# A change to a kernel

A Trainium2 kernel in Tile for eight cores. Each change is traced through the code before it is run; then its result is given, and at the end why.

## The inputs

From the reference program:

~~~python
kernel_name = 'mk_prb_d1_jaxref_r4_e0f608'
~~~

The reference program's inputs, by name, type and shape, before any split over the cores:

~~~text
L0_attn_x: bfloat16 [2, 2048, 512]
L0_attn_qkv_w: bfloat16 [1536, 512]
L0_attn_qkv_norm_w: bfloat16 [512]
L0_attn_proj_w: bfloat16 [512, 512]
L0_attn_proj_norm_w: bfloat16 [512]
L0_attn_norm_w: bfloat16 [512]
L0_attn_s: bfloat16 [16]
L0_ffn_w_gate: bfloat16 [512, 8]
L0_ffn_w_gate_up: bfloat16 [8, 512, 512]
L0_ffn_w_down: bfloat16 [8, 256, 512]
L0_ffn_w_sh_gate_up: bfloat16 [512, 2048]
L0_ffn_w_sh_down: bfloat16 [1024, 512]
~~~

## The kernel

This version passes the check below. Parts that the changes do not touch are left out, as marked.

~~~python
import numpy as np
from concourse import mybir, bass
from concourse.libnrt import ArmIdentity
from concourse.kernels.custom_comms.operand import get_peer_info
BF = mybir.dt.bfloat16
F32 = mybir.dt.float32
U32 = mybir.dt.uint32
U16 = mybir.dt.uint16
A = mybir.AluOpType
AF = mybir.ActivationFunctionType
X = mybir.AxisListType.X
ET = mybir.EngineType
C0, C1, C2 = 128, 64, 320
CAP = 8 * (C0 + C1)
EPS32 = float(np.finfo(np.float32).eps)
# ... lines 16 to 18 left out
def kernel(tc, ins, outs):
# ... lines 20 to 23 left out
    V, S, P, T = nc.vector, nc.scalar, nc.gpsimd, nc.tensor
# ... lines 25 to 32 left out
    with contextlib.ExitStack() as es:
        cp = es.enter_context(tc.sbuf_pool(name="const", bufs=1))
        wk = es.enter_context(tc.sbuf_pool(name="work", bufs=2))
        ps = es.enter_context(tc.psum_pool(name="ps", bufs=8))
        def bank(dt=F32, cols=512):
            t = ps.tile([128, cols], dt, name="pb")
            return t
        xt = [cp.tile([128, 512], BF, name=f"x{i}") for i in range(4)]
        for i in range(4):
            (nc.sync if i % 2 == 0 else nc.scalar).dma_start(out=xt[i][:], in_=x[0, i * 128:(i + 1) * 128, :])
        wg = cp.tile([128, 4, 8], BF, name="wg")
        nc.scalar.dma_start(out=wg[:], in_=ins["L0_ffn_w_gate"].rearrange("(k p) e -> p k e", p=128))
        sbf = cp.tile([128, 16], BF, name="sbf")
        nc.scalar.dma_start(out=sbf[:], in_=ins["L0_attn_s"][None, :].to_broadcast([128, 16]))
        wsg = [cp.tile([128, 2, 4, 512], BF, name=f"wsg{i}", tag=f"ev{i}") for i in range(2)]
        shg = ins["L0_ffn_w_sh_gate_up"].rearrange("(k p) f -> p k f", p=128)
        qn = cp.tile([128, 12, 512], BF, name="qn", tag="ev2")
        pn = cp.tile([128, 4, 512], BF, name="pn", tag="s2")
# ... lines 51 to 60 stand in the diff
        nc.sync.dma_start(out=ptab[:], in_=tabd[bass.ds(pid, 1), :].to_broadcast([128, 16]))
        nrm = cp.tile([128, 3, 4], BF, name="nrm")
        for n, key in enumerate(("L0_attn_qkv_norm_w", "L0_attn_norm_w", "L0_attn_proj_norm_w")):
            nc.sync.dma_start(out=nrm[:, n, :], in_=ins[key].rearrange("(k p) -> p k", p=128),
                                allow_slow_non_contiguous=True)
        nc.sync.dma_start(out=pn[:], in_=ins["L0_attn_proj_w"].rearrange("(o p) i -> p o i", p=128))
        xg = tc.dram_tile([4096, 512], BF, name="xg")
        eo = tc.dram_tile([4096, 512], BF, name="eo")
        zero = cp.tile([128, 512], BF, name="zero", tag="s3")
        V.memset(zero[:], 0.0)
        nc.sync.dma_start(out=xg[0:CAP, :].rearrange("(n p) c -> p n c", p=128),
                          in_=zero[:].unsqueeze(1).to_broadcast([128, CAP // 128, 512]))
# ... lines 73 to 75 left out
        wsd = cp.tile([128, 8, 512], BF, name="wsd")
        for e in range(8):
            nc.sync.dma_start(out=weg[e], in_=ins["L0_ffn_w_gate_up"][e].rearrange("(k p) f -> p k f", p=128))
        for e in range(8):
            nc.sync.dma_start(out=wed[e][:], in_=ins["L0_ffn_w_down"][e].rearrange("(k p) f -> p k f", p=128))
        nc.sync.dma_start(out=wsd[:], in_=ins["L0_ffn_w_sh_down"].rearrange("(k p) f -> p k f", p=128))
        ones_b = cp.tile([128, 128], BF, name="ones_b")
        V.memset(ones_b[:], 1.0)
# ... lines 84 to 89 stand in the diff
        P.iota(diff[:], pattern=[[1, 128]], base=0, channel_multiplier=-1, allow_small_or_imprecise_dtypes=True)
        iota8 = cp.tile([128, 8], F32, name="iota8")
        P.iota(iota8[:], pattern=[[1, 8]], base=0, channel_multiplier=0, allow_small_or_imprecise_dtypes=True)
        iota_t = cp.tile([128, 128], F32, name="iota_t")
        P.iota(iota_t[:], pattern=[[1, 128]], base=0, channel_multiplier=0, allow_small_or_imprecise_dtypes=True)
        rev = cp.tile([128, 1], F32, name="rev")
        P.iota(rev[:], pattern=[[0, 1]], base=128, channel_multiplier=-1, allow_small_or_imprecise_dtypes=True)
        utri = cp.tile([128, 128], BF, name="utri")
        P.affine_select(out=utri[:], in_=ones_b[:], pattern=[[1, 128]], compare_op=A.is_gt,
# ... lines 99 to 113 stand in the diff
        xn = cp.tile([128, 4, 512], BF, name="xn", tag="xn")
        for i in range(4):
            pt = bank(BF, 512)
            for k in range(4):
                T.transpose(pt[:, k * 128:(k + 1) * 128], xt[i][:, k * 128:(k + 1) * 128], ident[:])
            S.copy(out=xT[:, :, i * 128:(i + 1) * 128], in_=pt[:].rearrange("p (k t) -> p k t", k=4))
        for i in range(4):
            V.tensor_scalar(out=xn[:, i, :], in0=xt[i][:], scalar1=rstd[:, i:i + 1], scalar2=nmr[:, i:i + 1],
                            op0=A.mult, op1=A.add)
            pt = bank(BF, 512)
            for k in range(4):
                T.transpose(pt[:, k * 128:(k + 1) * 128], xn[:, i, k * 128:(k + 1) * 128], ident[:])
            V.tensor_copy(out=xnT[:, :, i * 128:(i + 1) * 128], in_=pt[:].rearrange("p (k t) -> p k t", k=4))
        pr = bank()
        for i in range(4):
            for k in range(4):
                T.matmul(pr[:, i * 8:(i + 1) * 8], lhsT=xT[:, k, i * 128:(i + 1) * 128], rhs=wg[:, k, :],
                         start=(k == 0), stop=(k == 3))
        prc = bank()
        for k in range(4):
            T.matmul(prc[:, 0:8], lhsT=ones_b[:], rhs=wg[:, k, :], start=(k == 0), stop=(k == 3))
        wgs = cp.tile([128, 8], F32, name="wgs")
        S.copy(out=wgs[:], in_=prc[:, 0:8])
        lg = cp.tile([128, 4, 8], F32, name="lg")
        mx = cp.tile([128, 4, 8], F32, name="mx")
        mi = cp.tile([128, 4, 8], U32, name="mi")
        mif = cp.tile([128, 4, 2], F32, name="mif")
        for i in range(4):
            t1 = wk.tile([128, 8], F32, name="t1")
            V.tensor_scalar(out=t1[:], in0=wgs[:], scalar1=nmr[:, i:i + 1], scalar2=None, op0=A.mult)
            V.scalar_tensor_tensor(out=lg[:, i, :], in0=pr[:, i * 8:(i + 1) * 8], scalar=rstd[:, i:i + 1],
# ... lines 145 to 150 stand in the diff
        sel = cp.tile([128, 4, 8], BF, name="sel")
        V.tensor_tensor(out=sel[:], in0=oh[:, :, 0, :], in1=oh[:, :, 1, :], op=A.add)
        selc = cp.tile([128, 5, 8], BF, name="selc")
        V.memset(selc[:, 0, :], 0.0)
        for i in range(4):
            V.tensor_tensor(out=selc[:, i + 1, :], in0=selc[:, i, :], in1=sel[:, i, :], op=A.add)
        prk = bank()
        T.matmul(prk[:, 0:32], lhsT=utri[:], rhs=sel[:].rearrange("p i e -> p (i e)"), start=True, stop=False)
        T.matmul(prk[:, 0:32], lhsT=ones_b[:], rhs=selc[:, 0:4, :].rearrange("p i e -> p (i e)"), start=False, stop=True)
        T.matmul(prk[:, 32:40], lhsT=ones_b[:], rhs=selc[:, 4, :], start=True, stop=True)
        steps = cp.tile([128, 3, 8], F32, name="steps")
        V.tensor_scalar(out=steps[:, 0, :], in0=iota8[:], scalar1=float(C0), scalar2=None, op0=A.mult)
        V.tensor_scalar(out=steps[:, 1, :], in0=iota8[:], scalar1=float(C1 - C0), scalar2=float(8 * C0 - C0), op0=A.mult, op1=A.add)
        V.tensor_scalar(out=steps[:, 2, :], in0=iota8[:], scalar1=float(C2 - C1), scalar2=float(8 * C1 - C1), op0=A.mult, op1=A.add)
# ... lines 165 to 167 left out
        def stp(n):
            return steps[:, n, :].unsqueeze(1).to_broadcast([128, 4, 8])
        V.tensor_tensor(out=rk[:], in0=rv, in1=stp(0), op=A.add)
        V.scalar_tensor_tensor(out=rr[:], in0=rv, scalar=float(C0), in1=stp(1), op0=A.is_ge, op1=A.mult)
        V.tensor_tensor(out=rk[:], in0=rk[:], in1=rr[:], op=A.add)
        V.scalar_tensor_tensor(out=rr[:], in0=rv, scalar=float(C0 + C1), in1=stp(2), op0=A.is_ge, op1=A.mult)
        V.tensor_tensor(out=rk[:], in0=rk[:], in1=rr[:], op=A.add)
        V.tensor_tensor(out=oh[:], in0=oh[:], in1=rk[:].unsqueeze(2).to_broadcast([128, 4, 2, 8]), op=A.mult)
        posf = cp.tile([128, 4, 2], F32, name="posf")
        V.tensor_reduce(out=posf[:], in_=oh[:], axis=X, op=A.add)
        pos = cp.tile([128, 8], U32, name="pos")
        V.tensor_copy(out=pos[:], in_=posf[:].rearrange("p i n -> p (i n)"))
        posc = cp.tile([128, 8], U32, name="posc")
        V.tensor_scalar(out=posc[:], in0=posf[:].rearrange("p i n -> p (i n)"), scalar1=float(CAP - 1), scalar2=None, op0=A.min)
        cmax = cp.tile([128, 1], F32, name="cmax")
        V.tensor_reduce(out=cmax[:], in_=prk[:, 32:40], axis=X, op=A.max)
        ovf = cp.tile([128, 1], U32, name="ovf")
        V.tensor_scalar(out=ovf[:], in0=cmax[:], scalar1=float(C0 + C1), scalar2=None, op0=A.is_gt)
        scat = []
        for i in range(4):
            for n in range(2):
                b = P.indirect_dma_start(out=xg[:, :], out_offset=bass.IndirectOffsetOnAxis(ap=pos[:, 2 * i + n:2 * i + n + 1], axis=0),
                                         in_=xn[:, i, :], in_offset=None)
# ... lines 191 to 229 stand in the diff
        S.activation(out=th[:], in_=dl[:], func=AF.Tanh, scale=0.5)
        w12 = cp.tile([128, 2, 4], F32, name="w12")
        P.tensor_scalar(out=w12[:, 0, :], in0=th[:], scalar1=0.5, scalar2=0.5, op0=A.mult, op1=A.add)
        P.tensor_scalar(out=w12[:, 1, :], in0=th[:], scalar1=-0.5, scalar2=0.5, op0=A.mult, op1=A.add)
        nrmf = cp.tile([128, 3, 4], F32, name="nrmf")
        P.tensor_copy(out=nrmf[:], in_=nrm[:])
        npw = cp.tile([128, 4], F32, name="npw")
        P.tensor_tensor(out=npw[:], in0=nrmf[:, 1, :], in1=nrmf[:, 2, :], op=A.mult)
        nrm2 = cp.tile([128, 4, 2], BF, name="nrm2")
        P.memset(nrm2[:], 1.0)
        P.tensor_tensor(out=nrm2[:, :, 1], in0=nrmf[:, 1, :], in1=nrmf[:, 1, :], op=A.mult)
        for k in range(4):
            V.tensor_scalar(out=hT[:, k, :], in0=xnT[:, k, :], scalar1=nrmf[:, 0, k:k + 1], scalar2=None, op0=A.mult)
        csq = cp.tile([128, 4], F32, name="csq")
        V.tensor_tensor(out=csq[:], in0=rstd[:], in1=rstd[:], op=A.mult)
# ... lines 245 to 300 stand in the diff
        kl = cp.tile([128, 4, 512], BF, name="kl", tag="s3")
        for g in range(4):
            pq = bank()
            for k in range(4):
                T.matmul(pq[:], lhsT=qT_w[:, k, 512 + g * 128:512 + (g + 1) * 128], rhs=hT[:, k, :],
                         start=(k == 0), stop=(k == 3))
            S.copy(out=kT[:, g, :], in_=pq[:])
        for i in range(4):
            pv = bank()
            for k in range(4):
                T.matmul(pv[:], lhsT=hT[:, k, i * 128:(i + 1) * 128], rhs=qT_w[:, k, 1024:1536],
                         start=(k == 0), stop=(k == 3))
            S.activation(out=vn[:, i, :], in_=pv[:], func=AF.Copy, scale=csq[:, i:i + 1])
        Lst = cp.tile([128, 5, 4, 32], F32, name="Lst")
        P.memset(Lst[:, 0, :, :], 0.0)
        for i in range(4):
            pt = bank(BF, 512)
            for g in range(4):
                T.transpose(pt[:, g * 128:(g + 1) * 128], kT[:, g, i * 128:(i + 1) * 128], ident[:])
# ... lines 320 to 325 stand in the diff
                         rhs=vn[:, i, g * 128:(g + 1) * 128], start=True, stop=True)
            tmp = wk.tile([128, 4, 32], F32, name="tmp")
            V.tensor_tensor(out=tmp[:], in0=Lst[:, i, :, :], in1=lamn(1).unsqueeze(2).to_broadcast([128, 4, 32]), op=A.mult)
            for j in range(4):
                sl = slice(32 * j, 32 * j + 32)
                V.tensor_tensor(out=Lst[sl, i + 1, :, :], in0=tmp[sl, :, :],
                                in1=pk[sl, :].rearrange("p (g c) -> p g c", g=4)[:, :, 32 * j:32 * j + 32], op=A.add)
        Fst = cp.tile([128, 128], F32, name="Fst")
        V.tensor_copy(out=Fst[:], in_=Lst[:, 4, :, :].rearrange("p g e -> p (g e)"))
        Sall = cp.tile([128, 8, 128], F32, name="Sall")
        inv = {ArmIdentity(k, n=128).logical: ArmIdentity(k, n=128).pa for k in range(128)}
# ... lines 337 to 352 stand in the diff
            return b
        stores = []
        def expert_pair(p):
            xm = wk.tile([128, 2, 512], BF, name="xm")
            xo = wk.tile([128, 512], BF, name="xo")
            after_scatter(nc.sync.dma_start(out=xm[:], in_=xg[2 * p * C0:(2 * p + 2) * C0, :].rearrange("(e s) c -> s e c", e=2)))
            after_scatter(nc.sync.dma_start(out=xo[:], in_=xg[8 * C0 + 2 * p * C1:8 * C0 + (2 * p + 2) * C1, :]))
            xgT = wk.tile([128, 4, 2, C0 + C1], BF, name="xgT")
            pt = bank(BF, 1024)
            for k in range(4):
                for e in range(2):
                    T.transpose(pt[:, (2 * k + e) * 128:(2 * k + e + 1) * 128], xm[:, e, k * 128:(k + 1) * 128], ident[:])
            S.copy(out=xgT[:, :, :, 0:C0], in_=pt[:].rearrange("p (k e s) -> p k e s", k=4, e=2))
            pt = bank(BF, 512)
            for k in range(4):
                T.transpose(pt[:, k * 128:(k + 1) * 128], xo[:, k * 128:(k + 1) * 128], ident[:])
            V.tensor_copy(out=xgT[:, :, :, C0:C0 + C1], in_=pt[:].rearrange("p (k e s) -> p k e s", k=4, e=2))
            act = wk.tile([128, 2, 2, C0 + C1], BF, name="act")
            for e in range(2):
                pg, pu = bank(), bank()
                for f in range(2):
                    for k in range(4):
                        T.matmul(pg[:, f * 192:(f + 1) * 192], lhsT=weg[2 * p + e][:, k, f * 128:(f + 1) * 128],
                                 rhs=xgT[:, k, e, :], start=(k == 0), stop=(k == 3))
                for f in range(2):
                    for k in range(4):
                        T.matmul(pu[:, f * 192:(f + 1) * 192], lhsT=weg[2 * p + e][:, k, 256 + f * 128:256 + (f + 1) * 128],
                                 rhs=xgT[:, k, e, :], start=(k == 0), stop=(k == 3))
                sg = wk.tile([128, 2, 192], BF, name="sge")
                S.activation(out=sg[:], in_=pg[:, 0:384].rearrange("p (f s) -> p f s", f=2), func=AF.Silu)
                V.tensor_tensor(out=act[:, e, :, :], in0=sg[:], in1=pu[:, 0:384].rearrange("p (f s) -> p f s", f=2), op=A.mult)
            em = wk.tile([128, 2, 512], BF, name="em")
            for e in range(2):
                po = bank()
                for f in range(2):
                    T.matmul(po[:], lhsT=act[:, e, f, 0:C0], rhs=wed[2 * p + e][:, f, :], start=(f == 0), stop=(f == 1))
                if e == 0:
                    S.copy(out=em[:, e, :], in_=po[:])
                else:
                    V.tensor_copy(out=em[:, e, :], in_=po[:])
            stores.append(nc.sync.dma_start(out=eo[2 * p * C0:(2 * p + 2) * C0, :].rearrange("(e s) c -> s e c", e=2), in_=em[:]))
            po = bank()
            for e in range(2):
                for f in range(2):
                    T.matmul(po[64 * e:64 * e + 64, :], lhsT=act[:, e, f, C0:C0 + C1], rhs=wed[2 * p + e][:, f, :],
                             start=(f == 0), stop=(f == 1), skip_group_check=True)
            eov = wk.tile([128, 512], BF, name="eov", bufs=1)
            S.copy(out=eov[:], in_=po[:])
            stores.append(nc.sync.dma_start(out=eo[8 * C0 + 2 * p * C1:8 * C0 + (2 * p + 2) * C1, :], in_=eov[:]))
        Sin = cp.tile([128, 4, 32], F32, name="Sin")
        oTw = cp.tile([128, 4, 512], BF, name="oTw", tag="s1")
        osq = cp.tile([128, 4, 512], BF, name="osq", tag="s2")
        sbds = [cp.tile([128, 4, 128], BF, name=f"sbd{i}") for i in range(2)]
        for t in sbds:
            P.memset(t[:], 0.0)
        def attn_in():
            sm = cp.tile([128, 8, 4, 32], F32, name="sm", tag="s3")
            V.tensor_tensor(out=sm[:], in0=Sall[:].rearrange("p r (g e) -> p r g e", g=4),
# ... lines 411 to 424 stand in the diff
                for j in range(4):
                    sl = slice(32 * j, 32 * j + 32)
                    T.matmul(pbs[j][:, g * 128:(g + 1) * 128], lhsT=kT[sl, g, tk], rhs=qT[sl, g, tk],
# ... lines 428 to 435 stand in the diff
                         start=(g == 0), stop=False, skip_group_check=True)
            for g in range(4):
                for j in range(4):
                    h = 4 * g + j
                    T.matmul(po[32 * j:32 * j + 32, g * 128:(g + 1) * 128], lhsT=vn[:, i, h * 32:(h + 1) * 32],
                             rhs=pts[j][:, g, :], start=False, stop=(g == 3), skip_group_check=True)
# ... lines 442 to 499 stand in the diff
            for i in range(4):
                V.tensor_scalar(out=fb[:, 10, :], in0=xt[i][:], scalar1=rstd[:, i:i + 1], scalar2=nmr[:, i:i + 1],
                                op0=A.mult, op1=A.add)
                pt = bank(BF, 512)
                for k in range(4):
                    T.transpose(pt[:, k * 128:(k + 1) * 128], fb[:, 10, k * 128:(k + 1) * 128], ident[:])
                V.tensor_copy(out=fb[:, 0:4, i * 128:(i + 1) * 128], in_=pt[:].rearrange("p (k t) -> p k t", k=4))
                V.tensor_copy(out=acct[:, i, :], in_=xt[i][:])
            for e in range(8):
                cb = wk.tile([128, 4], F32, name="cb", bufs=1)
                ca = wk.tile([128, 4], F32, name="ca", bufs=1)
                for n, c in ((0, cb), (1, ca)):
                    V.tensor_scalar(out=c[:], in0=mif[:, :, n], scalar1=float(e), scalar2=None, op0=A.is_equal)
                    V.tensor_tensor(out=c[:], in0=c[:], in1=w12[:, n, :], op=A.mult)
                V.tensor_tensor(out=cb[:], in0=cb[:], in1=ca[:], op=A.add)
                nc.sync.dma_start(out=fb[:, 4:8, :], in_=ins["L0_ffn_w_gate_up"][e].rearrange("(k p) f -> p k f", p=128))
                nc.sync.dma_start(out=fb[:, 8:10, :], in_=ins["L0_ffn_w_down"][e].rearrange("(k p) f -> p k f", p=128))
                for f in range(2):
                    pg, pu = bank(), bank()
                    for k in range(4):
                        T.matmul(pg[:], lhsT=fb[:, 4 + k, f * 128:(f + 1) * 128], rhs=fb[:, k, :], start=(k == 0), stop=(k == 3))
                    for k in range(4):
                        T.matmul(pu[:], lhsT=fb[:, 4 + k, 256 + f * 128:256 + (f + 1) * 128], rhs=fb[:, k, :],
                                 start=(k == 0), stop=(k == 3))
                    S.activation(out=fb[:, 10 + f, :], in_=pg[:], func=AF.Silu)
                    V.tensor_tensor(out=fb[:, 10 + f, :], in0=fb[:, 10 + f, :], in1=pu[:], op=A.mult)
                for i in range(4):
                    po = bank()
                    for f in range(2):
                        T.matmul(po[:], lhsT=fb[:, 10 + f, i * 128:(i + 1) * 128], rhs=fb[:, 8 + f, :],
                                 start=(f == 0), stop=(f == 1))
                    V.scalar_tensor_tensor(out=acct[:, i, :], in0=po[:], scalar=cb[:, i:i + 1], in1=acct[:, i, :],
# ... lines 532 to 546 stand in the diff
                peer = get_peer_info(arm.pa, dst)
                cc.remote_dma(every[i][:, r, :], fin, remote_sem=cc.sems[i], pid=peer.peer_pid,
                              routing_id=peer.peer_routing_id, dma_engine_mask=peer.peer_dma_mask)
                if r == 0:
                    tot = sum(bin(get_peer_info(inv[arm.logical + q], dst).peer_dma_mask).count("1") for q in range(8))
                    cc.wait_inc(cc.sems[i], tot, acquire=[every[i][:]])
                    nc.sync.dma_start(out=arms_out[i], in_=every[i][:])
~~~

## The check

Each version is built for the chip and then run in the instruction-level simulator with its race detector on. The run must end, and the outputs must be finite and agree with the reference within bounds. A version can fail by a data race, a semaphore race, a deadlock, NaN or inf, wrong values, a read of memory that it has not written, or a refusal by the build. The simulator fills memory that was never written with NaN and refuses most reads of bytes that still belong to an earlier tile. Tile gives a tile its slot at its first write; tiles of one tag take their slots in the order in which the code first writes them, while other ready work may be reordered; a deadlock over slots is found when the kernel is built. The race detector takes semaphore waits and drains, with what follows from them, as order. Queue order serves between TensorE's matmuls and transposes, except in the row-tile case below; on another engine it does not order a compute instruction's write after an earlier compute instruction's read, whatever the distance. It also counts as data races, when nothing orders them, two engines on one PSUM bank and 32-partition quadrant, reads included; two matmuls from different row tiles of one tiling mode into one bank and quadrant; and two Pool instructions in which different Q7 cores both read or both write the same 16 partitions, the cores being counted from each operand's start partition. A wait on an engine's compute instruction covers its earlier compute instructions. Most reads of SBUF or PSUM bytes last written under another tensor's name are refused, padding included.

## Change 1, to the kernel above

~~~diff
--- before.py
+++ after.py
@@ -51,10 +51,10 @@
         qv = ins["L0_attn_qkv_w"].rearrange("(o p) i -> p o i", p=128)
         def ld_wsg(i):
             nc.sync.dma_start(out=wsg[i % 2][:, i // 2], in_=shg[:, :, i * 512:(i + 1) * 512])
+        for h in (1, 2, 0):
+            nc.sync.dma_start(out=qn[:, h * 4:(h + 1) * 4, :], in_=qv[:, h * 4:(h + 1) * 4, :])
         ld_wsg(0)
         ld_wsg(2)
-        for h in range(2):
-            nc.sync.dma_start(out=qn[:, h * 6:(h + 1) * 6, :], in_=qv[:, h * 6:(h + 1) * 6, :])
         ld_wsg(1)
         ld_wsg(3)
         ptab = cp.tile([128, 16], F32, name="ptab")
@@ -84,6 +84,8 @@
         ident = cp.tile([128, 128], BF, name="ident")
         P.affine_select(out=ident[:], in_=ones_b[:], pattern=[[-1, 128]], compare_op=A.is_equal,
                         fill=0.0, base=0, channel_multiplier=1)
+        ones_f = cp.tile([128, 128], F32, name="ones_f")
+        V.memset(ones_f[:], 1.0)
         neghalf = cp.tile([128, 4], F32, name="neghalf")
         V.memset(neghalf[:], -0.5)
         diff = cp.tile([128, 128], F32, name="diff")
@@ -99,15 +101,17 @@
                         fill=0.0, base=0, channel_multiplier=-1)
         st = cp.tile([128, 4, 6], F32, name="st")
         mv = cp.tile([128, 4, 2], F32, name="mv")
-        for i in range(4):
-            V.bn_stats(out=st[:, i, :], in_=xt[i][:])
-            V.bn_aggr(out=mv[:, i, :], in_=st[:, i, :])
         ve = cp.tile([128, 4], F32, name="ve")
-        V.tensor_scalar(out=ve[:], in0=mv[:, :, 1], scalar1=1e-5, scalar2=None, op0=A.add)
         rstd = cp.tile([128, 4], F32, name="rstd")
-        P.tensor_tensor(out=rstd[:], in0=ve[:], in1=neghalf[:], op=A.pow)
         nmr = cp.tile([128, 4], F32, name="nmr")
-        V.scalar_tensor_tensor(out=nmr[:], in0=mv[:, :, 0], scalar=-1.0, in1=rstd[:], op0=A.mult, op1=A.mult)
+        for h in range(2):
+            sl = slice(2 * h, 2 * h + 2)
+            for i in (2 * h, 2 * h + 1):
+                V.bn_stats(out=st[:, i, :], in_=xt[i][:])
+                V.bn_aggr(out=mv[:, i, :], in_=st[:, i, :])
+            V.tensor_scalar(out=ve[:, sl], in0=mv[:, sl, 1], scalar1=1e-5, scalar2=None, op0=A.add)
+            P.tensor_tensor(out=rstd[:, sl], in0=ve[:, sl], in1=neghalf[:, sl], op=A.pow)
+            V.scalar_tensor_tensor(out=nmr[:, sl], in0=mv[:, sl, 0], scalar=-1.0, in1=rstd[:, sl], op0=A.mult, op1=A.mult)
         xT = cp.tile([128, 4, 512], BF, name="xT", tag="s1")
         xh = cp.tile([128, 2, 4, 512], BF, name="xh", tag="xh")
         xnT, hT = xh[:, 0], xh[:, 1]
@@ -145,6 +149,90 @@
                                    in1=t1[:], op0=A.mult, op1=A.add)
             V.max_with_indices(out_max=mx[:, i, :], out_indices=mi[:, i, :], in_=lg[:, i, :])
         V.tensor_copy(out=mif[:], in_=mi[:, :, 0:2])
+        wm = cp.tile([128, 2], F32, name="wm")
+        thr = cp.tile([128, 4], F32, name="thr")
+        qT_w = cp.tile([128, 4, 1536], BF, name="qT_w", tag="qT_w")
+        pT_w = cp.tile([128, 4, 512], BF, name="pT_w", tag="xn")
+        asum = cp.tile([128, 8], F32, name="asum")
+        def quant_in(src, no, dst, col, order, on_v):
+            for m, o in enumerate(order):
+                sl = src[:, o:o + 2, :].rearrange("p o i -> p (o i)")
+                pt = bank(BF, 1024)
+                for k in range(4):
+                    for oo in range(2):
+                        T.transpose(pt[:, (k * 2 + oo) * 128:(k * 2 + oo + 1) * 128], src[:, o + oo, k * 128:(k + 1) * 128], ident[:])
+                ptv = pt[:].rearrange("p (k c) -> p k c", k=4)
+                if m in on_v:
+                    S.copy(out=dst[:, :, o * 128:(o + 2) * 128], in_=ptv)
+                    V.tensor_reduce(out=asum[:, col + m:col + m + 1], in_=sl, axis=X, op=A.add, apply_absolute_value=True)
+                else:
+                    V.tensor_copy(out=dst[:, :, o * 128:(o + 2) * 128], in_=ptv)
+                    scr = wk.tile([128, 1024], BF, name="tb", bufs=1)
+                    S.activation(out=scr[:], in_=sl, func=AF.Abs, accum_out=asum[:, col + m:col + m + 1])
+        def quant_mean(n, no, col):
+            asm = cp.tile([128, 1], F32, name=f"asm{n}")
+            V.tensor_reduce(out=asm[:], in_=asum[:, col:col + no // 2], axis=X, op=A.add)
+            pm = bank()
+            T.matmul(pm[:, 0:1], lhsT=ones_f[:], rhs=asm[:], start=True, stop=True)
+            V.tensor_scalar(out=wm[:, n:n + 1], in0=pm[:, 0:1], scalar1=1.0 / (no * 65536), scalar2=1e-5,
+                            op0=A.mult, op1=A.max)
+            for m in range(2):
+                V.tensor_scalar(out=thr[:, 2 * n + m:2 * n + m + 1], in0=wm[:, n:n + 1], scalar1=0.5 - m, scalar2=None, op0=A.mult)
+        def quant_out(n, dst, cs):
+            for c in cs:
+                sl = dst[:, :, c:c + 256]
+                ta = wk.tile([128, 4, 256], BF, name="ta")
+                tb = wk.tile([128, 4, 256], BF, name="tb", bufs=1)
+                V.tensor_scalar(out=ta[:], in0=sl, scalar1=thr[:, 2 * n:2 * n + 1], scalar2=None, op0=A.is_gt)
+                V.tensor_scalar(out=tb[:], in0=sl, scalar1=thr[:, 2 * n + 1:2 * n + 2], scalar2=None, op0=A.is_lt)
+                V.tensor_tensor(out=sl, in0=ta[:], in1=tb[:], op=A.subtract)
+        quant_in(qn, 12, qT_w, 0, (4, 6, 8, 10, 0, 2), (0, 3))
+        nsb = cp.tile([128, 16], F32, name="nsb")
+        P.tensor_scalar(out=nsb[:], in0=sbf[:], scalar1=-1.0, scalar2=None, op0=A.mult)
+        nsp = cp.tile([128, 4], F32, name="nsp")
+        for j in range(4):
+            P.tensor_copy(out=nsp[32 * j:32 * j + 32, :], in_=nsb[32 * j:32 * j + 32, j:16:4])
+        dcl = cp.tile([128, 128], F32, name="dcl")
+        P.tensor_scalar(out=dcl[:], in0=diff[:], scalar1=0.0, scalar2=None, op0=A.max)
+        mask = cp.tile([128, 4, 4, 128], BF, name="mask")
+        marg = cp.tile([128, 4, 4, 128], F32, name="marg", tag="acts")
+        for j in range(4):
+            P.tensor_tensor(out=marg[:, j, :, :], in0=dcl[:].unsqueeze(1).to_broadcast([128, 4, 128]),
+                            in1=nsb[:, j:16:4].unsqueeze(2).to_broadcast([128, 4, 128]), op=A.mult)
+        S.activation(out=mask[:], in_=marg[:], func=AF.Exp)
+        for j in range(4):
+            P.affine_select(out=mask[:, j, :, :], in_=mask[:, j, :, :], pattern=[[0, 4], [1, 128]],
+                            compare_op=A.is_ge, fill=0.0, base=0, channel_multiplier=-1)
+        lamt = cp.tile([128, 4, 128], BF, name="lamt")
+        for g in range(4):
+            S.activation(out=lamt[:, g, :], in_=iota_t[:], func=AF.Exp, scale=nsp[:, g:g + 1])
+        earg = cp.tile([128, 64], F32, name="earg")
+        P.tensor_scalar(out=earg[:, 0:16], in0=nsb[:], scalar1=rev[:, 0:1], scalar2=None, op0=A.mult)
+        for n in range(4):
+            P.tensor_scalar(out=earg[:, 16 + 4 * n:20 + 4 * n], in0=nsp[:], scalar1=128.0 * n, scalar2=None, op0=A.mult)
+        P.tensor_tensor(out=earg[:, 32:64].rearrange("p (r g) -> p r g", g=4),
+                        in0=ptab[:, 0:8].unsqueeze(2).to_broadcast([128, 8, 4]),
+                        in1=nsp[:].unsqueeze(1).to_broadcast([128, 8, 4]), op=A.mult)
+        eexp = cp.tile([128, 64], F32, name="eexp")
+        S.activation(out=eexp[:], in_=earg[:], func=AF.Exp)
+        coef = cp.tile([128, 8, 4], F32, name="coef")
+        P.tensor_tensor(out=coef[:], in0=eexp[:, 32:64].rearrange("p (r g) -> p r g", g=4),
+                        in1=ptab[:, 8:16].unsqueeze(2).to_broadcast([128, 8, 4]), op=A.mult)
+        lrev = eexp[:, 0:16]
+        def lamn(n):
+            return eexp[:, 16 + 4 * n:20 + 4 * n]
+        acts = cp.tile([128, 8, 512], BF, name="acts", tag="acts")
+        def shared_gu(f):
+            b, c = divmod(f, 4)
+            pg, pu = bank(), bank()
+            for k in range(4):
+                T.matmul(pg[:], lhsT=wsg[b][:, 0, k, c * 128:(c + 1) * 128], rhs=xnT[:, k, :], start=(k == 0), stop=(k == 3))
+            for k in range(4):
+                T.matmul(pu[:], lhsT=wsg[b][:, 1, k, c * 128:(c + 1) * 128], rhs=xnT[:, k, :], start=(k == 0), stop=(k == 3))
+            sg = wk.tile([128, 512], BF, name="sg")
+            S.activation(out=sg[:], in_=pg[:], func=AF.Silu)
+            V.tensor_tensor(out=acts[:, f, :], in0=sg[:], in1=pu[:], op=A.mult)
+        shared_gu(0)
         oh = cp.tile([128, 4, 2, 8], F32, name="oh")
         V.tensor_tensor(out=oh[:], in0=mif[:].unsqueeze(3).to_broadcast([128, 4, 2, 8]),
                         in1=iota8[:].unsqueeze(1).unsqueeze(1).to_broadcast([128, 4, 2, 8]), op=A.is_equal)
@@ -191,39 +279,8 @@
                 for o in scat:
                     tc.declare_no_dep(b.ins, o.ins, reason="rows of one dispatch are distinct")
                 scat.append(b)
-        nsb = cp.tile([128, 16], F32, name="nsb")
-        P.tensor_scalar(out=nsb[:], in0=sbf[:], scalar1=-1.0, scalar2=None, op0=A.mult)
-        nsp = cp.tile([128, 4], F32, name="nsp")
-        for j in range(4):
-            P.tensor_copy(out=nsp[32 * j:32 * j + 32, :], in_=nsb[32 * j:32 * j + 32, j:16:4])
-        dcl = cp.tile([128, 128], F32, name="dcl")
-        P.tensor_scalar(out=dcl[:], in0=diff[:], scalar1=0.0, scalar2=None, op0=A.max)
-        mask = cp.tile([128, 4, 4, 128], BF, name="mask")
-        for j in range(4):
-            for g in range(4):
-                h = 4 * g + j
-                S.activation(out=mask[:, j, g, :], in_=dcl[:], func=AF.Exp, scale=nsb[:, h:h + 1])
-        for j in range(4):
-            P.affine_select(out=mask[:, j, :, :], in_=mask[:, j, :, :], pattern=[[0, 4], [1, 128]],
-                            compare_op=A.is_ge, fill=0.0, base=0, channel_multiplier=-1)
-        lamt = cp.tile([128, 4, 128], BF, name="lamt")
-        for g in range(4):
-            S.activation(out=lamt[:, g, :], in_=iota_t[:], func=AF.Exp, scale=nsp[:, g:g + 1])
-        earg = cp.tile([128, 64], F32, name="earg")
-        P.tensor_scalar(out=earg[:, 0:16], in0=nsb[:], scalar1=rev[:, 0:1], scalar2=None, op0=A.mult)
-        for n in range(4):
-            P.tensor_scalar(out=earg[:, 16 + 4 * n:20 + 4 * n], in0=nsp[:], scalar1=128.0 * n, scalar2=None, op0=A.mult)
-        P.tensor_tensor(out=earg[:, 32:64].rearrange("p (r g) -> p r g", g=4),
-                        in0=ptab[:, 0:8].unsqueeze(2).to_broadcast([128, 8, 4]),
-                        in1=nsp[:].unsqueeze(1).to_broadcast([128, 8, 4]), op=A.mult)
-        eexp = cp.tile([128, 64], F32, name="eexp")
-        S.activation(out=eexp[:], in_=earg[:], func=AF.Exp)
-        coef = cp.tile([128, 8, 4], F32, name="coef")
-        P.tensor_tensor(out=coef[:], in0=eexp[:, 32:64].rearrange("p (r g) -> p r g", g=4),
-                        in1=ptab[:, 8:16].unsqueeze(2).to_broadcast([128, 8, 4]), op=A.mult)
-        lrev = eexp[:, 0:16]
-        def lamn(n):
-            return eexp[:, 16 + 4 * n:20 + 4 * n]
+        quant_mean(0, 12, 0)
+        shared_gu(1)
         dl = cp.tile([128, 4], F32, name="dl")
         V.tensor_tensor(out=dl[:], in0=mx[:, :, 0], in1=mx[:, :, 1], op=A.subtract)
         th = cp.tile([128, 4], F32, name="th")
@@ -245,56 +302,14 @@
         V.tensor_tensor(out=csq[:], in0=csq[:], in1=mv[:, :, 1], op=A.mult)
         V.tensor_scalar(out=csq[:], in0=csq[:], scalar1=EPS32, scalar2=None, op0=A.add)
         V.reciprocal(out=csq[:], in_=csq[:])
-        wm = cp.tile([128, 2], F32, name="wm")
-        thr = cp.tile([128, 4], F32, name="thr")
-        qT_w = cp.tile([128, 4, 1536], BF, name="qT_w", tag="qT_w")
-        pT_w = cp.tile([128, 4, 512], BF, name="pT_w", tag="xn")
-        def quant(src, n, no, dst):
-            pm = bank()
-            for o in range(0, no, 2):
-                ta = wk.tile([128, 1024], BF, name="ta", bufs=2)
-                V.tensor_scalar(out=ta[:].bitcast(U16), in0=src[:, o:o + 2, :].rearrange("p o i -> p (o i)").bitcast(U16),
-                                scalar1=0x7FFF, scalar2=None, op0=A.bitwise_and)
-                for oo in range(2):
-                    T.matmul(pm[:], lhsT=ones_b[:], rhs=ta[:, oo * 512:(oo + 1) * 512], start=(o + oo == 0),
-                             stop=(o + oo == no - 1))
-            V.tensor_reduce(out=wm[:, n:n + 1], in_=pm[:], axis=X, op=A.add)
-            V.tensor_scalar(out=wm[:, n:n + 1], in0=wm[:, n:n + 1], scalar1=1.0 / (no * 65536), scalar2=1e-5,
-                            op0=A.mult, op1=A.max)
-            for m in range(2):
-                V.tensor_scalar(out=thr[:, 2 * n + m:2 * n + m + 1], in0=wm[:, n:n + 1], scalar1=0.5 - m, scalar2=None, op0=A.mult)
-            order = list(range(4, no, 2)) + [0, 2] if no > 4 else [0, 2]
-            for o in order:
-                sl = src[:, o:o + 2, :].rearrange("p o i -> p (o i)")
-                ta = wk.tile([128, 1024], BF, name="ta", bufs=2)
-                tb = wk.tile([128, 1024], BF, name="tb", bufs=1)
-                V.tensor_scalar(out=ta[:], in0=sl, scalar1=thr[:, 2 * n:2 * n + 1], scalar2=None, op0=A.is_gt)
-                V.tensor_scalar(out=tb[:], in0=sl, scalar1=thr[:, 2 * n + 1:2 * n + 2], scalar2=None, op0=A.is_lt)
-                V.tensor_tensor(out=ta[:], in0=ta[:], in1=tb[:], op=A.subtract)
-                pt = bank(BF, 1024)
-                for k in range(4):
-                    for oo in range(2):
-                        T.transpose(pt[:, (k * 2 + oo) * 128:(k * 2 + oo + 1) * 128],
-                                    ta[:, oo * 512 + k * 128: oo * 512 + (k + 1) * 128], ident[:])
-                S.activation(out=dst[:, :, o * 128:(o + 2) * 128], in_=pt[:].rearrange("p (k c) -> p k c", k=4),
-                             func=AF.Copy)
-        acts = cp.tile([128, 8, 512], BF, name="acts")
-        def shared_gu(f):
-            b, c = divmod(f, 4)
-            pg, pu = bank(), bank()
-            for k in range(4):
-                T.matmul(pg[:], lhsT=wsg[b][:, 0, k, c * 128:(c + 1) * 128], rhs=xnT[:, k, :], start=(k == 0), stop=(k == 3))
-            for k in range(4):
-                T.matmul(pu[:], lhsT=wsg[b][:, 1, k, c * 128:(c + 1) * 128], rhs=xnT[:, k, :], start=(k == 0), stop=(k == 3))
-            sg = wk.tile([128, 512], BF, name="sg")
-            S.activation(out=sg[:], in_=pg[:], func=AF.Silu)
-            V.tensor_tensor(out=acts[:, f, :], in0=sg[:], in1=pu[:], op=A.mult)
-        for f in range(4):
-            shared_gu(f)
-        quant(qn, 0, 12, qT_w)
+        quant_out(0, qT_w, (512, 768, 1024, 1280, 0, 256))
+        shared_gu(2)
+        shared_gu(3)
+        quant_in(pn, 4, pT_w, 6, (0, 2), (1,))
+        quant_mean(1, 4, 6)
         for f in range(4, 8):
             shared_gu(f)
-        qT = cp.tile([128, 4, 512], BF, name="qT")
+        qT = cp.tile([128, 4, 512], BF, name="qT", tag="qT")
         qlT = cp.tile([128, 4, 512], BF, name="qlT")
         kT = cp.tile([128, 4, 512], BF, name="kT", tag="kT")
         vn = cp.tile([128, 4, 512], BF, name="vn")
@@ -320,6 +335,16 @@
             V.tensor_tensor(out=kl[:, i, :].rearrange("p (h d) -> p h d", d=32),
                             in0=pt[:].rearrange("p (h d) -> p h d", d=32),
                             in1=lrev.unsqueeze(2).to_broadcast([128, 16, 32]), op=A.mult)
+        for g in range(4):
+            pq = bank()
+            for k in range(4):
+                T.matmul(pq[:], lhsT=qT_w[:, k, g * 128:(g + 1) * 128], rhs=hT[:, k, :],
+                         start=(k == 0), stop=(k == 3))
+            S.copy(out=qT[:, g, :], in_=pq[:])
+            P.tensor_tensor(out=qlT[:, g, :].rearrange("p (c t) -> p c t", c=4),
+                            in0=qT[:, g, :].rearrange("p (c t) -> p c t", c=4),
+                            in1=lamt[:, g, :].unsqueeze(1).to_broadcast([128, 4, 128]), op=A.mult)
+        for i in range(4):
             pk = bank()
             for g in range(4):
                 T.matmul(pk[:, g * 128:(g + 1) * 128], lhsT=kl[:, i, g * 128:(g + 1) * 128],
@@ -337,16 +362,6 @@
         with tc.collective(replica_groups=[list(range(8))], shared_outs=[Sall[:]], sems=1) as cc:
             inc = cc.remote_dma_broadcast_einops(Sall[:], Fst[:], remote_sem=cc.sems[0], repeat="R p f -> S p R f")
             cc.wait_inc(cc.sems[0], inc, acquire=[Sall[:]])
-        for g in range(4):
-            pq = bank()
-            for k in range(4):
-                T.matmul(pq[:], lhsT=qT_w[:, k, g * 128:(g + 1) * 128], rhs=hT[:, k, :],
-                         start=(k == 0), stop=(k == 3))
-            S.copy(out=qT[:, g, :], in_=pq[:])
-            P.tensor_tensor(out=qlT[:, g, :].rearrange("p (c t) -> p c t", c=4),
-                            in0=qT[:, g, :].rearrange("p (c t) -> p c t", c=4),
-                            in1=lamt[:, g, :].unsqueeze(1).to_broadcast([128, 4, 128]), op=A.mult)
-        quant(pn, 1, 4, pT_w)
         def after_scatter(b):
             for o in scat:
                 tc.add_manual_dep(b.ins, o.ins.name, DEP, reason="dispatch rows")
@@ -411,14 +426,8 @@
                             in1=coef[:].unsqueeze(3).to_broadcast([128, 8, 4, 32]), op=A.mult)
             V.tensor_reduce(out=Sin[:].rearrange("p g e -> p (g e)"),
                             in_=sm[:].rearrange("p r g e -> p (g e) r"), axis=X, op=A.add)
-        def attn(i):
+        def scores(i):
             tk = slice(i * 128, (i + 1) * 128)
-            sbd = sbds[i % 2]
-            sx = wk.tile([128, 4, 32], F32, name="sx")
-            V.tensor_tensor(out=sx[:], in0=Sin[:], in1=lamn(i).unsqueeze(2).to_broadcast([128, 4, 32]), op=A.mult)
-            for j in range(4):
-                sl = slice(32 * j, 32 * j + 32)
-                V.tensor_tensor(out=sbd[sl, :, 32 * j:32 * j + 32], in0=sx[sl, :, :], in1=Lst[sl, i, :, :], op=A.add)
             pts = []
             pbs = [bank() for j in range(4)]
             for g in range(4):
@@ -428,8 +437,36 @@
                              start=True, stop=True)
             for j in range(4):
                 pp = wk.tile([128, 4, 128], BF, name=f"pp{j}", bufs=2)
-                V.tensor_tensor(out=pp[:], in0=pbs[j][:].rearrange("p (g t) -> p g t", g=4), in1=mask[:, j, :, :], op=A.mult)
+                pv = pbs[j][:].rearrange("p (g t) -> p g t", g=4)
+                if j >= 2:
+                    S.copy(out=pp[:], in_=pv)
+                    pv = pp[:]
+                V.tensor_tensor(out=pp[:], in0=pv, in1=mask[:, j, :, :], op=A.mult)
                 pts.append(pp)
+            return pts
+        m3 = cp.tile([128, 2], F32, name="m3")
+        kz = cp.tile([128, 1], F32, name="kz")
+        cz = cp.tile([128, 4], F32, name="cz")
+        asc = cp.tile([128, 4], F32, name="asc")
+        zz = cp.tile([128, 4], F32, name="zz")
+        def asc_const():
+            V.tensor_tensor(out=m3[:, 0:1], in0=wm[:, 0:1], in1=wm[:, 0:1], op=A.mult)
+            V.tensor_tensor(out=m3[:, 0:1], in0=m3[:, 0:1], in1=wm[:, 0:1], op=A.mult)
+            V.tensor_tensor(out=m3[:, 0:1], in0=m3[:, 0:1], in1=m3[:, 0:1], op=A.mult)
+            V.tensor_scalar(out=cz[:], in0=csq[:], scalar1=m3[:, 0:1], scalar2=1.0 / 32.0, op0=A.mult, op1=A.mult)
+            V.reciprocal(out=cz[:], in_=cz[:])
+            V.tensor_tensor(out=kz[:], in0=wm[:, 1:2], in1=wm[:, 1:2], op=A.mult)
+            V.reciprocal(out=kz[:], in_=kz[:])
+            V.tensor_scalar(out=cz[:], in0=cz[:], scalar1=1e-6 * EPS32, scalar2=kz[:, 0:1], op0=A.mult, op1=A.mult)
+            V.tensor_scalar(out=kz[:], in0=kz[:], scalar1=1.0 / 512, scalar2=None, op0=A.mult)
+        def attn(i, pts):
+            tk = slice(i * 128, (i + 1) * 128)
+            sbd = sbds[i % 2]
+            sx = wk.tile([128, 4, 32], F32, name="sx", bufs=1)
+            V.tensor_tensor(out=sx[:], in0=Sin[:], in1=lamn(i).unsqueeze(2).to_broadcast([128, 4, 32]), op=A.mult)
+            for j in range(4):
+                sl = slice(32 * j, 32 * j + 32)
+                V.tensor_tensor(out=sbd[sl, :, 32 * j:32 * j + 32], in0=sx[sl, :, :], in1=Lst[sl, i, :, :], op=A.add)
             po = bank()
             for g in range(4):
                 T.matmul(po[:, g * 128:(g + 1) * 128], lhsT=sbd[:, g, :], rhs=qlT[:, g, tk],
@@ -442,58 +479,48 @@
             S.activation(out=osq[:, :, tk], in_=po[:].rearrange("p (g t) -> p g t", g=4), func=AF.Square)
             V.tensor_tensor(out=oTw[:, :, tk], in0=po[:].rearrange("p (g t) -> p g t", g=4),
                             in1=npw[:].unsqueeze(2).to_broadcast([128, 4, 128]), op=A.mult)
+            pss = bank()
+            for g in range(4):
+                T.matmul(pss[:, 0:2], lhsT=osq[:, g, tk], rhs=nrm2[:, g, :], start=(g == 0), stop=(g == 3))
+            V.tensor_copy(out=zz[:, i:i + 1], in_=pss[:, 1:2])
+            V.scalar_tensor_tensor(out=zz[:, i:i + 1], in0=pss[:, 0:1], scalar=EPS32, in1=zz[:, i:i + 1], op0=A.mult, op1=A.add)
+            V.tensor_scalar(out=zz[:, i:i + 1], in0=zz[:, i:i + 1], scalar1=kz[:, 0:1], scalar2=cz[:, i:i + 1],
+                            op0=A.mult, op1=A.add)
+            P.tensor_tensor(out=asc[:, i:i + 1], in0=zz[:, i:i + 1], in1=neghalf[:, 0:1], op=A.pow)
+        def shared_down(i):
+            pf = bank()
+            for f in range(8):
+                T.matmul(pf[:], lhsT=acts[:, f, i * 128:(i + 1) * 128], rhs=wsd[:, f, :], start=(f == 0), stop=(f == 7))
+            return pf
+        quant_out(1, pT_w, (0, 256))
+        asc_const()
         expert_pair(0)
+        expert_pair(1)
         attn_in()
-        attn(0)
-        attn(1)
-        expert_pair(1)
-        attn(2)
-        attn(3)
+        pts = {0: scores(0)}
         expert_pair(2)
+        pts[1] = scores(1)
         expert_pair(3)
-        pss = bank()
-        for i in range(4):
-            for g in range(4):
-                T.matmul(pss[:, i * 2:i * 2 + 2], lhsT=osq[:, g, i * 128:(i + 1) * 128], rhs=nrm2[:, g, :],
-                         start=(g == 0), stop=(g == 3))
-        pssv = pss[:, 0:8].rearrange("p (i n) -> p i n", n=2)
-        g2 = cp.tile([128, 4], F32, name="g2")
-        m3 = cp.tile([128, 2], F32, name="m3")
-        V.tensor_tensor(out=m3[:, 0:1], in0=wm[:, 0:1], in1=wm[:, 0:1], op=A.mult)
-        V.tensor_tensor(out=m3[:, 0:1], in0=m3[:, 0:1], in1=wm[:, 0:1], op=A.mult)
-        V.tensor_tensor(out=m3[:, 1:2], in0=m3[:, 0:1], in1=m3[:, 0:1], op=A.mult)
-        V.tensor_scalar(out=g2[:], in0=csq[:], scalar1=m3[:, 1:2], scalar2=1.0 / 32.0, op0=A.mult, op1=A.mult)
-        q1 = cp.tile([128, 4], F32, name="q1")
-        V.scalar_tensor_tensor(out=q1[:], in0=pssv[:, :, 0], scalar=1.0 / 512, in1=g2[:], op0=A.mult, op1=A.mult)
-        V.tensor_scalar(out=q1[:], in0=q1[:], scalar1=1e-6, scalar2=None, op0=A.add)
-        V.reciprocal(out=q1[:], in_=q1[:])
-        V.tensor_tensor(out=q1[:], in0=q1[:], in1=g2[:], op=A.mult)
-        q2 = cp.tile([128, 4], F32, name="q2")
-        V.scalar_tensor_tensor(out=q2[:], in0=pssv[:, :, 1], scalar=1.0 / 512, in1=q1[:], op0=A.mult, op1=A.mult)
-        V.tensor_scalar(out=q2[:], in0=q2[:], scalar1=EPS32, scalar2=None, op0=A.add)
-        V.reciprocal(out=q2[:], in_=q2[:])
-        V.tensor_tensor(out=q2[:], in0=q2[:], in1=q1[:], op=A.mult)
-        poshalf = cp.tile([128, 4], F32, name="poshalf")
-        P.memset(poshalf[:], 0.5)
-        asc = cp.tile([128, 4], F32, name="asc")
-        P.tensor_tensor(out=asc[:], in0=q2[:], in1=poshalf[:], op=A.pow)
-        V.tensor_scalar(out=asc[:], in0=asc[:], scalar1=wm[:, 1:2], scalar2=None, op0=A.mult)
         arms_out = out.rearrange("b n c -> (b n) c").rearrange("(r i p) c -> i p r c", r=8, p=128)
         every = [cp.tile([128, 8, 512], BF, name=f"every{i}", tag=("ev0", "ev1", "ev2", "wp1")[i]) for i in range(4)]
         cc = es.enter_context(tc.collective(replica_groups=[list(range(8))],
                                             shared_outs=[e[:] for e in every], sems=4))
         gtt = cp.tile([128, 8, 512], BF, name="gtt", tag="xh")
         acct = cp.tile([128, 4, 512], F32, name="acct", tag="wp0")
-        fint = cp.tile([128, 4, 512], BF, name="fint", tag="kT")
-        accs = []
+        fint = cp.tile([128, 4, 512], BF, name="fint", tag="wp2")
         for i in range(4):
             acc = acct[:, i, :]
             for n in range(2):
                 P.indirect_dma_start(out=gtt[:, 2 * i + n, :], out_offset=None, in_=eo[:, :],
                                      in_offset=bass.IndirectOffsetOnAxis(ap=posc[:, 2 * i + n:2 * i + n + 1], axis=0))
+        attn(0, pts[0])
+        pfs = {0: shared_down(0)}
+        attn(1, pts[1])
+        for i in range(4):
+            acc = acct[:, i, :]
+            for n in range(2):
                 V.scalar_tensor_tensor(out=acc, in0=gtt[:, 2 * i + n, :], scalar=w12[:, n, i:i + 1],
                                        in1=xt[i][:] if n == 0 else acc, op0=A.mult, op1=A.add)
-            accs.append(acc)
         rov = nc.values_load(ovf[0:1, 0:1], min_val=0, max_val=1)
         with tc.If(rov > 0):
             fb = cp.tile([128, 12, 512], BF, name="fb", tag="qT_w")
@@ -532,15 +559,15 @@
                                            op0=A.mult, op1=A.add)
         for i in range(4):
             tk = slice(i * 128, (i + 1) * 128)
-            pf = bank()
-            for f in range(8):
-                T.matmul(pf[:], lhsT=acts[:, f, tk], rhs=wsd[:, f, :], start=(f == 0), stop=(f == 7))
+            if i >= 2:
+                attn(i, scores(i))
+            pf = pfs[i] if i in pfs else shared_down(i)
             pj = bank()
             for g in range(4):
                 T.matmul(pj[:], lhsT=oTw[:, g, tk], rhs=pT_w[:, g, :], start=(g == 0), stop=(g == 3))
-            V.tensor_tensor(out=accs[i], in0=accs[i], in1=pf[:], op=A.add)
             fin = fint[:, i, :]
-            V.scalar_tensor_tensor(out=fin, in0=pj[:], scalar=asc[:, i:i + 1], in1=accs[i], op0=A.mult, op1=A.add)
+            V.scalar_tensor_tensor(out=acct[:, i, :], in0=pj[:], scalar=asc[:, i:i + 1], in1=acct[:, i, :], op0=A.mult, op1=A.add)
+            V.tensor_tensor(out=fin, in0=acct[:, i, :], in1=pf[:], op=A.add)
             for arm in tc.SwitchCoreId([ET.Pool, ET.SP], n=128):
                 r = arm.logical % 8
                 dst = inv[arm.logical - r]
~~~

### Trace

**Step 1. The diff, hunk by hunk.**
- `qn` arrives in three 4-row DMAs, h = 1, 2, 0, ahead of `wsg`.
- `ones_f` is added, fp32 [128,128].
- The statistics run in halves over columns 0:2 and 2:4 of `ve`, `rstd` and `nmr`.
- `quant` becomes `quant_in`, `quant_mean` and `quant_out`. New `asum`; `qT_w` and `pT_w` (tag "xn") are written earlier; tags "ta" and "tb".
- The decay tables move up. `marg` (tag "acts") is new. `acts` and `shared_gu(0)` move up.
- `qT` is computed between the `kl` loop and the `pk` loop, before the first collective.
- `scores` is split from `attn`; `sx` gets bufs=1; `asc_const`, `cz`, `kz` and `zz` are new; `pss` becomes one bank per i.
- The tail: `fint` goes to tag "wp2", gathers come before `attn(0)`, `pfs[0]` is held over the `If`, and `attn(2)` and `attn(3)` follow the `If`.

**Step 2. Loads and statistics.** h = 1, 2, 0 covers rows 4:8, 8:12 and 0:4, so all 12 rows of `qn` are written. With h=0, `sl` is 0:2 and i = 0, 1; with h=1 it is 2:4 and i = 2, 3. `neghalf` is set by `V.memset(neghalf[:], -0.5)` before the loop. All four columns of `rstd` exist before the `xn` loop.

**Step 3. `quant_in`: layout and coverage.** For `qn`, order (4,6,8,10,0,2) gives m = 0..5, so columns 0..5 of `asum` are written. m = 0 and 3 take `V.tensor_reduce`, the others `accum_out`. For `pn`, m = 0, 1 write columns 6 and 7. `quant_mean` reads 0:6 and 6:8, exactly those. A PSUM tile holds 1024 bf16, or 2048 bytes: one bank. The transpose lands at `(k * 2 + oo) * 128`, and the view "p (k c)" with c = 256 matches `dst[:, :, o*128:(o+2)*128]`. Does `accum_out` need a seeded column? The Trainium skill has the accumulator output sum the fp32 results along the free dimension into the engine's accumulator, and has the accumulator delivered as an output; nothing describes an earlier memory value as an input.

**Step 4. The mean and the ternary values.** The old code summed 512 columns of a ones product. The new one sums per partition in fp32, then `T.matmul(pm[:, 0:1], lhsT=ones_f[:], rhs=asm[:])`, fp32 on both sides, adds across partitions. The divisor 12·65536 = 786432 = 1536·512. For `pn` it is 4·65536 = 512·512. `quant_out` compares the transposed copy instead of the source. A transpose leaves values alone, so the signs agree. The column starts (512,768,1024,1280,0,256) cover 1536 columns.

**Step 5. Tags of the earlier work.** `marg` is 2048 fp32 = 8192 bytes, `acts` 4096 bf16 = 8192 bytes. `marg` is read once, by `S.activation(out=mask[:], in_=marg[:], func=AF.Exp)`, before `shared_gu(0)` first writes `acts`. `scr` is [128,1024] bf16 in "tb" with bufs=1, the same 2048 bytes as `tb`; each use ends before the next first write. `pT_w` takes the slot of `xn` in `quant_in(pn…)`, after the scatters that read `xn` in code order, so no tile waits on a later one.

**Step 6. The mask on Pool.** `nsb[:, j:16:4]` over g picks h = 4g + j, the old scale. Pool writes SBUF only. Could the `nsp` copies, which start at partition 32j and so use cores 0 and 1, meet the `marg` reads of the same `nsb` rows by cores 2 to 7? In written order `dcl` stands between them, and `marg` reads `dcl`, a dependency Tile waits on; that wait covers the earlier copies. If the scheduler hoisted `dcl`, that argument would be missing and only reads of `nsb` would overlap. The printed lines do not settle the schedule, so this remains a possible, unproved risk. For writes there is no conflict: `nsp` and `marg` are different bytes.

**Step 7. `qT`, `kl` and the states.** The first i loop fills `kl[:, 0..3]`; the second reads `kl[:, i]`, `vn[:, i]` and `Lst[:, i]`. `lamt`, `lrev` and `lamn` are all written above. `hT` and `qT_w` are complete.

**Step 8. The new output scale.** Old: g2 = csq·w⁶/32, 1/q1 = s1/512 + 1e-6/g2, 1/q2 = s2/512 + EPS/q1, asc = w₁·√q2. Hence asc = ((s2 + EPS·s1)/(512·w₁²) + 1e-6·EPS/(g2·w₁²))^−½. `m3[:, 0:1]` becomes w², w³, w⁶. `cz` becomes 1/g2, then times 1e-6·EPS and `kz` = 1/w₁². Only then is `kz` divided by 512. `zz` starts from `pss[:, 1:2]` (weighted squares, `nrm2[:, :, 1]`), adds EPS·`pss[:, 0:1]`, then applies `kz` and `cz`. The algebra agrees. Each of those Vector instructions has at most one PSUM tensor input.

**Step 9. Score slots and banks.** `pp{j}` has two slots: scores(0) and scores(1) fill them, attn(0) and attn(1) read them, and only then do scores(2) and scores(3) write. For j ≥ 2, `S.copy` evacuates and Vector multiplies in place, same shape. scores uses four banks, one per row tile. At the tail, bank `pfs[0]` stays live: scores(2) would come after i=0 has read it in any case. Inside the `If` at most `pg`, `pu` or `po` add to it, below eight.

**Step 10. Late readers against reused slots.** attn(2) and scores(2) still read `kT`, `qT`, `qlT`, `vn`, `mask`, `Lst`, `sbds`. `fint` was in "kT", which would now collide; it is moved to "wp2". The lines naming "wp2" are left out; `fint` is first written after every `expert_pair`. `fb` takes `qT_w`, last read by the `kT`, `vn` and `qT` matmuls. `gtt` takes "xh", whose `xnT` and `hT` readers all stand earlier. `every` takes ev0..2 and wp1, not read by attn.

**Step 11. Waits at the tail.** The gathers wait on the `eo` stores, which depend only on experts. Receiver core 0 may hold a queue in `cc.wait_inc(cc.sems[0]…)` before its `asc` for i=2. Senders' sums need only `Sall`, exchanged earlier, so no ring of waits forms.

**Step 12. Order of the sum.** `acct` gets asc·pj, then `fin` adds `pf`: the same three terms. Fp32 rounding order alone differs.

**Step 13. Weighing.** No certain fault was found. The riskiest new access is the `kT` read by scores(2) and scores(3) after the output work has begun; `tag="wp2"` on `fint` closes it. A residual doubt is the Pool read overlap of step 6. The forecast is a pass.

Verdict before the run: it passes the check (chance of passing: 76 in 100).

### Result

The version deadlocked.

~~~text
concourse.bass_interp.DeadlockException: Deadlock detected!
Tile pb_1403 (needed by I-1400, BassTileConditionalBlock from kernel.py::525) is waiting for a slot of tag 'pb' (without tag= or offset=, a tile's tag is its name) of pool 'ps' (bufs=8); only 1 of that tag's slots is held (by pb_1331), but this control-flow block can't start until as many are free as its body uses.
If the tiles on a line above must be live at the same time, raise bufs= for their tag or give some of them another tag.
Core 0, ins I-1827, InstMatmult from kernel.py::567 deadlocked waiting for instruction I-1823, InstMatmult from kernel.py::556 to start in instruction I-1827
Core 0, ins I-1828, InstMatmult from kernel.py::567 deadlocked waiting for instruction I-1823, InstMatmult from kernel.py::556 to start in instruction I-1828
Core 0, ins I-1828, InstMatmult from kernel.py::567 deadlocked waiting for instruction I-1827, InstMatmult from kernel.py::567 to start in instruction I-1828
Core 0, ins I-1829, InstMatmult from kernel.py::567 deadlocked waiting for instruction I-1828, InstMatmult from kernel.py::567 to start in instruction I-1829
Core 0, ins I-1831, InstTensorScalarPtr from kernel.py::569 deadlocked waiting for instruction I-1813, InstTensorScalarPtr from kernel.py::558 to complete in instruction I-1831
Core 0, ins I-1831, InstTensorScalarPtr from kernel.py::569 deadlocked waiting for instruction I-1830, InstMatmult from kernel.py::567 to complete in instruction I-1831
Core 0, ins I-1831, InstTensorScalarPtr from kernel.py::569 deadlocked waiting for instruction I-1
~~~

## Trying a fix

The message says that `pb_1403`, needed by the conditional block I-1400, waits for a slot of tag `pb`, while only `pb_1331` holds one. The block starts only when as many slots are free as its body uses. The body first writes 4 `pt` banks, then 8 for each of 8 experts: 68 tiles, which cycle through all 8 slots. One bank is live across the `If`: `pfs = {0: shared_down(0)}` fills it before, and the i = 0 pass reads it after. Seven free slots never suffice. Step 9 counted only banks live together inside the body. The later matmul lines appear to be followers; the message is cut at I-1831. With this body, no bank may cross the `If`. Adding `pf` into `acct` before it would be lost, since the body rewrites `acct`; an SBUF copy needs space or rounding. So `shared_down(0)` goes after the block.

~~~diff
--- before.py
+++ after.py
@@ -515,5 +515,4 @@
                                      in_offset=bass.IndirectOffsetOnAxis(ap=posc[:, 2 * i + n:2 * i + n + 1], axis=0))
         attn(0, pts[0])
-        pfs = {0: shared_down(0)}
         attn(1, pts[1])
         for i in range(4):
@@ -562,5 +561,5 @@
             if i >= 2:
                 attn(i, scores(i))
-            pf = pfs[i] if i in pfs else shared_down(i)
+            pf = shared_down(i)
             pj = bank()
             for g in range(4):
~~~

After the patch every bank written before the `If` has its last reader before it: `attn(0)` and `attn(1)` consume their `po`, `pss` and score banks. All 8 slots can become free. After the block one pass needs four score banks, then `po`, `pss`, `pf` and `pj`, each released by readers already in line. The terms of the sum are unchanged. What remains is a fault that the deadlock hid, such as the Pool read overlap on `nsb` of step 6. Chance of passing: 77 in 100.

The patched version passed the check.

The run confirms that the `If` starts once no bank is held across it, and shows no further fault under the check; the patched version was not run on a chip. The patch cures the fault for the check and gives up only the early `shared_down(0)`. An SBUF copy of `pfs[0]` before the block was another place. The forecast has `attn(0)` and `attn(1)` consume "score banks"; `scores` had already read those out into `pp`, two by a multiply with the mask and two by `S.copy`.

## Why change 1 failed

The deciding rule is the message's own: a control-flow block enters only with all the slots that its body uses. What the try left unsaid is why waiting cannot end. The held bank is released by `V.tensor_tensor(out=fin, in0=acct[:, i, :], in1=pf[:], op=A.add)`; that add reads `acct`, and the block writes `acct`. The cycle closes inside one core. Before the change `pf = bank()` came after the `If`, so no bank was live across it.

On a chip. The build stops while the instructions are being ordered, so no program exists and nothing reaches a chip.

The trace in hindsight. Step 9 went wrong. It named the right bank, then closed with "Inside the `If` at most `pg`, `pu` or `po` add to it, below eight". That treats slots as recycled one by one, as in straight-line code, although a Tile `If` is scheduled as a discrete unit. Counting the body's `bank()` calls and noting where `pf` is read would have shown the danger.

Step 11 looked for a ring between cores, but not for one inside a core through the `If`. Its "may hold a queue in `cc.wait_inc`" is false: that call only declares a coming count, and this core's users of the `acquire=` buffers wait for it. Step 13's "riskiest new access", the `kT` read, was not the danger.

The Pool read overlap that step 6 left open stands in lines the patch does not touch, and the patched version passed. Step 6 clears the Pool writes because `nsp` and `marg` are different bytes. That reason is not enough, since the check's rule goes by the 16 partitions that different Q7 cores write.

To carry over. When a change keeps a tile of a pool live across a Tile `If`, add the slots of its tag that the whole body of the block may take to those held across it and compare with the tag's `bufs`, then check whether the held tile's reader depends on the block.
